# Start-up split of the first batch's load and statistics into two groups, a prefix sum of the expert counts on GpSimd, and a reordered hand-over from the feed-forward phase to attention

A Trainium2 kernel in raw Bass, reviewed for correctness before it was run.

## The reference

~~~python
import numpy as np
import jax
import jax.numpy as jnp
def _softmax(x, axis=-1):
    return jax.nn.softmax(x, axis=axis)
def _gelu(x):
    return jax.nn.gelu(x, approximate=True)
def _silu(x):
    return jax.nn.silu(x)
def _sigmoid(x):
    return jax.nn.sigmoid(x)
def _layernorm(x, axis=-1, eps=1e-05):
    m = jnp.mean(x, axis=axis, keepdims=True)
    v = jnp.var(x, axis=axis, keepdims=True)
    return (x - m) / jnp.sqrt(v + eps)
def _scatter_add(tgt, idx, src, axis=0):
    return tgt.at[idx].add(src)
def _segment_sum(src, seg, n):
    return jax.ops.segment_sum(src, seg, n)
kernel_name = 'mk_prb_d1_jaxref_r8_e9d5bd'
def setup_inputs(seed: int=0):
    np.random.seed(seed)
    _w = jnp.asarray
    def _L0_attn_setup():
        import jax, jax.numpy as jnp
        import numpy as np
        EMB, KDIM, B, S = (128, 64, 8, 256)
        key = jax.random.key(seed)
        kx, kq, kk, kv1, kv2 = jax.random.split(key, 5)
        def xavier(k, shape):
            fan_in, fan_out = shape
            lim = (6.0 / (fan_in + fan_out)) ** 0.5
            return jax.random.uniform(k, shape, jnp.float32, -lim, lim)
        return {'x': jax.random.normal(kx, (B, S, EMB), jnp.float32), 'w_q': xavier(kq, (EMB, KDIM)), 'w_k': xavier(kk, (EMB, KDIM)), 'w_v1': xavier(kv1, (EMB, KDIM)), 'w_v2': xavier(kv2, (KDIM, EMB))}
    _L0_attn_in = _L0_attn_setup()
    def _L0_ffn_setup():
        import jax, jax.numpy as jnp
        import numpy as np
        E = 16
        H = 128
        F = 256
        TOP_K = 1
        B, S = (2, 128)
        key = jax.random.key(seed)
        ks = jax.random.split(key, 7)
        s = 0.02
        return {'hidden_states': jax.random.normal(ks[0], (B, S, H), jnp.float32), 'w_router': jax.random.normal(ks[1], (E, H), jnp.float32) * s, 'gate_up_proj': jax.random.normal(ks[2], (E, H, 2 * F), jnp.float32) * s, 'down_proj': jax.random.normal(ks[3], (E, F, H), jnp.float32) * s, 'w_gate': jax.random.normal(ks[4], (F, H), jnp.float32) * s, 'w_up': jax.random.normal(ks[5], (F, H), jnp.float32) * s, 'w_down': jax.random.normal(ks[6], (H, F), jnp.float32) * s}
    _L0_ffn_in = _L0_ffn_setup()
    _d = {'L0_attn_x': _L0_attn_in['x'], 'L0_attn_w_q': _L0_attn_in['w_q'], 'L0_attn_w_k': _L0_attn_in['w_k'], 'L0_attn_w_v1': _L0_attn_in['w_v1'], 'L0_attn_w_v2': _L0_attn_in['w_v2'], 'L0_ffn_w_router': _L0_ffn_in['w_router'], 'L0_ffn_gate_up_proj': _L0_ffn_in['gate_up_proj'], 'L0_ffn_down_proj': _L0_ffn_in['down_proj'], 'L0_ffn_w_gate': _L0_ffn_in['w_gate'], 'L0_ffn_w_up': _L0_ffn_in['w_up'], 'L0_ffn_w_down': _L0_ffn_in['w_down']}
    _x0 = _d['L0_attn_x']
    _d['L0_attn_x'] = jax.random.normal(jax.random.fold_in(jax.random.key(seed), 1), (4, 1024, 128), dtype=_x0.dtype)
    del _x0
    return _d
def reference(L0_attn_x, L0_attn_w_q, L0_attn_w_k, L0_attn_w_v1, L0_attn_w_v2, L0_ffn_w_router, L0_ffn_gate_up_proj, L0_ffn_down_proj, L0_ffn_w_gate, L0_ffn_w_up, L0_ffn_w_down):
    def _L0_attn_ref(x, w_q, w_k, w_v1, w_v2):
        import jax, jax.numpy as jnp
        import numpy as np
        EMB, KDIM, B, S = (128, 64, 8, 256)
        seq = x.shape[1]
        queries = jnp.einsum('bse,ek->bsk', x, w_q)
        keys = jnp.einsum('bse,ek->bsk', x, w_k)
        scale = w_q.shape[1] ** (-0.5)
        scores = jnp.einsum('bqk,bsk->bqs', queries, keys) * scale
        causal = jnp.tril(jnp.ones((seq, seq), dtype=bool))
        scores = jnp.where(causal[None, :, :], scores, -jnp.inf)
        attn = jax.nn.softmax(scores, axis=-1)
        values = jnp.einsum('bsk,ke->bse', jnp.einsum('bse,ek->bsk', x, w_v1), w_v2)
        return jnp.einsum('bqs,bse->bqe', attn, values)
    def _L0_ffn_ref(hidden_states, w_router, gate_up_proj, down_proj, w_gate, w_up, w_down):
        import jax, jax.numpy as jnp
        import numpy as np
        E = 16
        H = 128
        F = 256
        TOP_K = 1
        B, S = (2, 128)
        b, s, h = hidden_states.shape
        x = hidden_states.reshape(-1, h)
        logits = x @ w_router.T
        _, top_idx = jax.lax.top_k(logits, TOP_K)
        mask = jax.nn.one_hot(top_idx, E, dtype=logits.dtype).sum(axis=1)
        scores = jax.nn.sigmoid(logits) * mask
        masked_inputs = scores.T[:, :, None] * x[None, :, :]
        gate_up = jnp.einsum('eth,ehf->etf', masked_inputs, gate_up_proj)
        gate, up = jnp.split(gate_up, 2, axis=-1)
        expert_out = jnp.einsum('etf,efh->eth', up * jax.nn.silu(gate), down_proj)
        shared = jax.nn.silu(x @ w_gate.T) * (x @ w_up.T) @ w_down.T
        out = shared + expert_out.sum(axis=0)
        return out.reshape(b, s, h)
    x = L0_attn_x
    xn = _layernorm(x, axis=-1)
    x = x + _L0_attn_ref(xn, L0_attn_w_q, L0_attn_w_k, L0_attn_w_v1, L0_attn_w_v2) + _L0_ffn_ref(xn, L0_ffn_w_router, L0_ffn_gate_up_proj, L0_ffn_down_proj, L0_ffn_w_gate, L0_ffn_w_up, L0_ffn_w_down)
    return x
_drawn_inputs = setup_inputs
def setup_inputs(seed=0):
    import zlib
    import numpy as np
    out = dict(_drawn_inputs(seed))
    spreads = {}
    factors = {'L0_ffn_w_router': 8.0,
     'L0_ffn_gate_up_proj': 8.0,
     'L0_ffn_down_proj': 8.0,
     'L0_ffn_w_gate': 6.961,
     'L0_ffn_w_up': 6.905,
     'L0_ffn_w_down': 6.879}
    for name, (base, spread) in spreads.items():
        noise = np.random.default_rng([zlib.crc32(name.encode()), seed]).standard_normal(out[name].shape)
        drawn = base * np.exp(spread * noise) if base else spread * noise
        out[name] = jnp.asarray(drawn.astype(out[name].dtype))
    for name, factor in factors.items():
        out[name] = (out[name] * factor).astype(out[name].dtype)
    return out
~~~

## The kernel before

This version passed the check below.

Parts that the change does not touch are left out, as marked.

~~~python
from contextlib import ExitStack
import numpy as np
import concourse.bass as bass
import concourse.mybir as mybir
from concourse.alu_op_type import AluOpType as ALU
ACT = mybir.ActivationFunctionType
AX = mybir.AxisListType
F32 = mybir.dt.float32
F32R = mybir.dt.float32r
BF16 = mybir.dt.bfloat16
I32 = mybir.dt.int32
U32 = mybir.dt.uint32
P = 128
GT = 4
GC = GT * P
EPS = 1e-5
MASKED = -3.0e38
NO_TOKEN = 1 << 20
def build(nc, x, w_small, w_gate_up, w_down, scratch, out):
    B, S, EMB = x.shape
    NT = B * S // P
    NG = NT // GT
    BT = S // P
    BG = BT // GT
    NE, FE = w_down.shape[1], w_down.shape[2]
    KD = 64
    FC = FE // P
    NS = scratch.shape[0] // P
    NP = NS // 2
    ROW = P + 1
    VR = P + NE
    EB = NE // B
# ... lines 33 to 38 left out
    WS = V20 + P
    assert w_small.shape[1] == WS
    STEPS = GT + 2 * GT
    with ExitStack() as ctx:
# ... lines 43 to 117 left out
        def psum(name, cols):
            return ctx.enter_context(nc.psum_tensor(name, [P, cols], F32))
        big = [psum(f"big{n}", 2 * GC) for n in range(2)]
        mid = [psum(f"mid{n}", GC) for n in range(2)]
        acc = [psum(f"acc{n}", GC) for n in range(2)]
        def sem(name, n=None):
            if n is None:
                return ctx.enter_context(nc.semaphore(name))
            return [ctx.enter_context(nc.semaphore(f"{name}{i}")) for i in range(n)]
        x_loaded, we_loaded, wed_loaded = sem("x_loaded", B), sem("we_loaded", B), sem("wed_loaded")
        ws_loaded = sem("ws_loaded")
        blanked, scratch_blank = sem("blanked"), sem("scratch_blank")
        const_made, const_step = sem("const_made"), sem("const_step")
        ws_split, ws_hi = sem("ws_split"), sem("ws_hi")
        v12_done, v12_hi = sem("v12_done"), sem("v12_hi")
        ln_step, var_ready, rstd_ready = sem("ln_step"), sem("var_ready"), sem("rstd_ready")
        xn_ready, rows_kept, xt_done = sem("xn_ready", 2), sem("rows_kept", 2), sem("xt_done", 2)
        xth_ready, xtl_ready = sem("xth_ready", 2), sem("xtl_ready", 2)
        vr_done, vr_kept = sem("vr_done", 2), sem("vr_kept", 2)
# ... lines 137 to 160 left out
        block = ctx.enter_context(nc.Block())
        def flat(ap):
            return ap.rearrange("p a b -> p (a b)")
        def spread(ap, n):
            return ap[:, :, None].to_broadcast([ap.shape[0], ap.shape[1], n])
        def repeat(ap, n):
            return ap[:, None, :].to_broadcast([ap.shape[0], n, ap.shape[1]])
        def phase_a(eng, step, between=None):
            step(0, True)
            with eng.Fori(1, B - 1) as b:
# ... lines 171 to 173 left out
            step(B - 1, False)
        def phase_c(eng, first_half, second_half, routing=None):
            first_half(0, True)
            if routing:
# ... lines 178 to 188 left out
            for p in range(NP - 2, NP + 2):
                step(p, p % 2)
        def live(p, loop):
            return loop or 0 <= p < NP
        @block.sync
        def _(sp):
            def load_x(b):
                sp.dma_start(res[:, b * BT:(b + 1) * BT, :], x_tiles[:, b * BT:(b + 1) * BT, :]
                             ).then_inc(x_loaded[b], 16)
            load_x(0)
            sp.dma_start(ws_raw[:, :], w_small).then_inc(ws_loaded, 16)
            load_x(1)
            for b in range(B):
                if b >= 2:
                    load_x(b)
                e = slice(b * EB, (b + 1) * EB)
                sp.dma_start(we_raw[:, e, :], w_gate_up[:, e, :]).then_inc(we_loaded[b], 16)
            sp.wait_ge(blanked, 2)
            sp.dma_start(scratch.rearrange("(t p) r -> p t r", p=P),
                         blank[:, None, :].to_broadcast([P, NS, ROW])).then_inc(scratch_blank, 16)
            sp.dma_start(wed[:, :, :], w_down).then_inc(wed_loaded, 16)
            def load_raw(col):
                for half in range(2):
                    at_half = slice(half * KD, (half + 1) * KD)
                    sp.dma_start(q_raw[at_half, :], qk_all[0:KD, bass.ds(col, S)]).then_inc(raw_ready, 16)
                    sp.dma_start(k_raw[at_half, :], qk_all[KD:P, bass.ds(col, S)]
                                 ).then_inc(raw_ready, 16)
            def store(t):
                sp.dma_start(out_tiles[:, bass.ds(t, GT), :], res[:, bass.ds(t, GT), :]).then_inc(out_written, 16)
            for u in range(2):
                sp.wait_ge(qk_kept[u], FIRST + 1)
# ... lines 220 to 233 left out
            for g in range(BG):
                sp.wait_ge(att_added[g], FIRST + B - 1)
                store((B - 2) * BT + g * GT)
            sp.wait_ge(row_sent, 16 * NT)
            def load_rows(first_slot, q):
                sp.dma_start(xe[q][:, :, :],
# ... lines 240 to 257 left out
        @block.gpsimd
        def _(pool):
            for s in primed:
                pool.sem_inc(s, FIRST)
            pool.memset(identf[:, :], 0.0).then_inc(const_step, 1)
            pool.memset(minus_half[:, :], -0.5).then_inc(const_made, 1)
            pool.wait_ge(const_step, 1)
            pool.affine_select(out=identf[:, :], in_=identf[:, :], compare_op=ALU.not_equal, fill=1.0, base=0,
                               pattern=[[-1, P]], channel_multiplier=1).then_inc(const_made, 1)
            def rsqrt(b):
                pool.wait_ge(var_ready, b + 1)
                t = bass.ds(b * BT, BT)
                pool.tensor_tensor(ln[7][:, t], ln[6][:, t], minus_half[:, :], ALU.pow).then_inc(rstd_ready, 1)
            pool.wait_ge(const_made, 2)
            rsqrt(0)
            pool.memset(blank[:, 0:P], 0.0).then_inc(blanked, 1)
            pool.memset(pair_code[:, :], 0.0).then_inc(const_made, 1)
            pool.memset(blank[:, P:ROW].bitcast(I32), NO_TOKEN).then_inc(blanked, 1)
            pool.memset(identb[:, :], 0.0).then_inc(const_step, 1)
            pool.memset(causal[:, :], 0.0).then_inc(const_step, 1)
            pool.memset(before[:, :], 1.0).then_inc(const_step, 1)
            pool.memset(upto[:, :, :], 1.0).then_inc(const_step, 1)
            pool.memset(onesb[:, :], 1.0).then_inc(const_made, 1)
            pool.wait_ge(const_step, 5)
            pool.affine_select(out=identb[:, :], in_=identb[:, :], compare_op=ALU.not_equal, fill=1.0, base=0,
                               pattern=[[-1, P]], channel_multiplier=1).then_inc(const_made, 1)
            pool.affine_select(out=causal[:, :], in_=causal[:, :], compare_op=ALU.is_ge, fill=MASKED, base=0,
                               pattern=[[-1, P]], channel_multiplier=1).then_inc(const_made, 1)
            pool.affine_select(out=before[:, :], in_=before[:, :], compare_op=ALU.is_gt, fill=0.0, base=0,
                               pattern=[[1, P]], channel_multiplier=-1).then_inc(const_made, 1)
            pool.affine_select(out=upto[:, :, :], in_=upto[:, :, :], compare_op=ALU.is_ge, fill=0.0, base=0,
                               pattern=[[1, NE], [-1, NE]], channel_multiplier=0).then_inc(const_made, 1)
            pool.iota(lastf[:, :], pattern=[[-1, NE]], base=NE, channel_multiplier=0,
                      allow_small_or_imprecise_dtypes=True).then_inc(const_made, 1)
            pool.iota(slotno[:, :], pattern=[[1, NS]], base=0, channel_multiplier=0,
                      allow_small_or_imprecise_dtypes=True).then_inc(const_made, 1)
            pool.iota(rows[:, :, P].bitcast(I32), pattern=[[P, NT]], base=0, channel_multiplier=1
                      ).then_inc(const_made, 1)
            def scaled_rows(b, u):
                t = bass.ds((2 * b + u) * GT, GT)
# ... lines 298 to 315 left out
            step_no = [0]
            def done(ins):
                step_no[0] += 1
                ins.then_inc(rt_step, 1)
                pool.wait_ge(rt_step, step_no[0])
            def sum_to_first(part, n):
                while n > 1:
                    n //= 2
                    done(pool.tensor_tensor(part(0, n), part(0, n), part(n, 2 * n), ALU.add))
            counts, upto_tiles, over = rt_counts[:, 0, :], rt_sel[:, :, 0], rt_eq[0:1, :, 0]
            tiles, start = (rt_small[:, i, :] for i in range(2))
            pool.wait_ge(ranks_kept, 2)
            sum_to_first(lambda a, b: rt_counts[:, a:b, :], NT)
            done(pool.tensor_scalar(tiles, counts, 1.0 / P, 0.5 - 0.5 / P, ALU.mult, ALU.add))
            done(pool.tensor_scalar(tiles, tiles, ROUND, None, ALU.add))
            done(pool.tensor_scalar(tiles, tiles, -ROUND, None, ALU.add))
            done(pool.tensor_tensor(rt_sel[:, :, :], upto[:, :, :], repeat(tiles, NE), ALU.mult))
            sum_to_first(lambda a, b: rt_sel[:, :, a:b], NE)
            done(pool.tensor_tensor(start, upto_tiles, tiles, ALU.subtract))
            done(pool.tensor_scalar(start, start, float(P), None, ALU.mult))
            done(pool.tensor_tensor(rt_ranks[:, :, :], rt_ranks[:, :, :], repeat(start, NT), ALU.add))
            done(pool.tensor_tensor(rt_ranks[:, :, :], rt_ranks[:, :, :], onehot[:, :, :], ALU.mult))
            sum_to_first(lambda a, b: rt_ranks[:, :, a:b], NE)
            pool.tensor_copy(slot[:, :], rt_ranks[:, :, 0]).then_inc(slots_ready, 1)
            done(pool.tensor_tensor(rt_eq[0:1, :, :], spread(slotno[0:1, :], NE), repeat(upto_tiles[0:1, :], NS),
                                    ALU.subtract))
            done(pool.tensor_scalar(rt_eq[0:1, :, :], rt_eq[0:1, :, :], 0.0, None, ALU.is_ge))
            sum_to_first(lambda a, b: rt_eq[0:1, :, a:b], NE)
            done(pool.tensor_scalar(over, over, float(NE - 1), None, ALU.min))
            pairs = over.rearrange("p (n v) -> p n v", v=2)
# ... lines 346 to 356 left out
            for t in range(NT):
                pool.indirect_dma_start(scratch, bass.IndirectOffsetOnAxis(ap=slot[:, t:t + 1], axis=0),
                                        rows[:, t, :], None).then_inc(row_sent, 16)
            for p in range(-AHEAD, NP):
                if p + AHEAD < NP:
# ... lines 362 to 371 left out
                        t = 2 * p + v
                        pool.indirect_dma_start(out_rows, bass.IndirectOffsetOnAxis(ap=ids[:, t:t + 1], axis=0),
                                                y[p % 2][:, v, :], None, bounds_check=NT * P - 1,
                                                oob_is_err=False, compute_op=ALU.add
                                                ).then_inc(y_added[p % 2], 16)
        @block.vector
        def _(dve):
            mean_e, m2_e, mean_o, m2_o = (stats[:, :, i] for i in (1, 2, 4, 5))
            total, mean, diff, sq, m2, both, var, rstd = ln
            LN_STEPS = BT + 6
            def statistics(b, first_tile=0, tiles=BT):
                for t in range(first_tile, first_tile + tiles):
                    dve.bn_stats(flat(stats[:, bass.ds(b * BT + t, 1), :]), flat(res[:, bass.ds(b * BT + t, 1), :])
                                 ).then_inc(ln_step, 1)
            def statistics_2(b):
                t = bass.ds(b * BT, BT)
                dve.wait_ge(ln_step, b * LN_STEPS + BT)
                dve.tensor_tensor(total[:, t], mean_e[:, t], mean_o[:, t], ALU.add).then_inc(ln_step, 1)
                dve.tensor_tensor(diff[:, t], mean_e[:, t], mean_o[:, t], ALU.subtract).then_inc(ln_step, 1)
                dve.tensor_tensor(m2[:, t], m2_e[:, t], m2_o[:, t], ALU.add).then_inc(ln_step, 1)
            def statistics_3(b):
                t = bass.ds(b * BT, BT)
                dve.wait_ge(ln_step, b * LN_STEPS + BT + 3)
                dve.tensor_scalar(mean[:, t], total[:, t], 0.5, None, ALU.mult).then_inc(ln_step, 1)
                dve.tensor_tensor(sq[:, t], diff[:, t], diff[:, t], ALU.mult).then_inc(ln_step, 1)
            def statistics_4(b):
                t = bass.ds(b * BT, BT)
                dve.wait_ge(ln_step, b * LN_STEPS + BT + 5)
                dve.scalar_tensor_tensor(out=both[:, t], in0=sq[:, t], scalar=P / 4, in1=m2[:, t], op0=ALU.mult,
                                         op1=ALU.add).then_inc(ln_step, 1)
            def statistics_5(b):
                t = bass.ds(b * BT, BT)
                dve.wait_ge(ln_step, b * LN_STEPS + BT + 6)
                dve.tensor_scalar(var[:, t], both[:, t], 1.0 / P, EPS, ALU.mult, ALU.add).then_inc(var_ready, 1)
            def normalize(b, u):
                t0 = (2 * b + u) * GT
                dve.wait_ge(xt_done[u], FIRST + b)
                dve.wait_ge(rows_kept[u], FIRST + b)
                dve.wait_ge(rstd_ready, b + 1)
                for t in range(GT):
                    last = dve.tensor_scalar(xn[u][:, t, :], flat(res[:, bass.ds(t0 + t, 1), :]),
                                             mean[:, bass.ds(t0 + t, 1)], rstd[:, bass.ds(t0 + t, 1)],
                                             ALU.subtract, ALU.mult)
                last.then_inc(xn_ready[u], 1)
            def xt_lo(b, u):
                dve.wait_ge(xth_ready[u], b + 1)
                dve.tensor_tensor(xtl[u][:, :], acc[u][:, :], xth[u][:, :].bitcast(F32), ALU.subtract
                                  ).then_inc(xtl_ready[u], 1)
            def hidden(b, u, c):
                g = 2 * b + u
                dve.wait_ge(sg_ready[c], g + 1)
                dve.wait_ge(ffn_done, FIRST + g)
                dve.tensor_tensor(h[c][:, :], sg[c][:, :], big[c][:, GC:2 * GC], ALU.mult).then_inc(h_ready[c], 1)
            def add_shared(b, u):
                g = 2 * b + u
                dve.wait_ge(ffn_done, FIRST + g + 1)
                r = flat(res[:, bass.ds(g * GT, GT), :])
                dve.tensor_tensor(r, acc[u][:, :], r, ALU.add).then_inc(shared_added[u], 1)
            def top_logit(b, u):
                g = 2 * b + u
# ... lines 432 to 434 left out
            def to_score(b, u):
                s = score[:, bass.ds((2 * b + u) * GT, GT)]
                dve.wait_ge(tanh_ready, 2 * b + u + 1)
                dve.tensor_scalar(s, s, 0.5, 0.5, ALU.mult, ALU.add).then_inc(score_ready, 1)
            def choose(b, part):
                t = bass.ds(b * BT, BT)
                eq, sel, first = hot_eq[:, :, :], hot_sel[:, :, :], hot_first[:, :]
# ... lines 442 to 446 left out
                    dve.wait_ge(hot_step, 3 * b + 1)
                    dve.tensor_tensor(sel, eq, repeat(lastf[:, :], BT), ALU.mult).then_inc(hot_step, 1)
                if part == 2:
                    dve.wait_ge(hot_step, 3 * b + 2)
                    dve.tensor_reduce(first, sel, AX.X, ALU.max).then_inc(hot_step, 1)
                if part == 3:
                    dve.wait_ge(hot_step, 3 * b + 3)
                    dve.tensor_tensor(onehot[:, t, :], sel, spread(first, NE), ALU.is_equal
                                      ).then_inc(onehot_ready, 1)
            dve.wait_ge(x_loaded[0], 16)
            for part in (statistics, statistics_2, statistics_3, statistics_4, statistics_5):
                part(0)
            dve.wait_ge(ws_loaded, 16)
            dve.tensor_copy(wsh[:, P:DOWN0], ws_raw[:, P:DOWN0]).then_inc(ws_hi, 1)
            for u in range(2):
                normalize(0, u)
            dve.wait_ge(ws_hi, 1)
            dve.tensor_tensor(wsl[:, P:DOWN0], ws_raw[:, P:DOWN0], wsh[:, P:DOWN0].bitcast(F32), ALU.subtract
                              ).then_inc(ws_split, 1)
            dve.wait_ge(v12_hi, 1)
            dve.tensor_tensor(wsl[:, 0:P], mid[1][:, 0:P], wsh[:, 0:P].bitcast(F32), ALU.subtract
                              ).then_inc(ws_split, 1)
            xt_lo(0, 0)
            dve.wait_ge(x_loaded[1], 16)
            dve.wait_ge(const_made, CONSTS)
            def step(b, more):
                if not (isinstance(b, int) and b == 0):
                    add_shared(b - 1, 1)
                top_logit(b, 0)
                if more:
                    statistics(b + 1, 0, BT // 2)
                hidden(b, 0, 0)
                xt_lo(b, 1)
                if more:
                    statistics(b + 1, BT // 2, BT // 2)
                    statistics_2(b + 1)
                to_score(b, 0)
                if more:
                    for part in (statistics_3, statistics_4, statistics_5):
                        part(b + 1)
                hidden(b, 0, 1)
                top_logit(b, 1)
                if more:
                    normalize(b + 1, 0)
# ... lines 491 to 502 left out
                if isinstance(b, int) and b == 0:
                    for n in range(2, B):
                        dve.wait_ge(x_loaded[n], 16)
            def split_lo(b, half):
                cols = slice(half * S // 2, (half + 1) * S // 2)
                dve.wait_ge(q_hi_ready, 2 * b + half + 1)
                dve.scalar_tensor_tensor(out=q_hl[KD:P, cols], in0=q_raw[KD:P, cols], scalar=float(KD) ** -0.5,
                                         in1=q_hl[KD:P, cols].bitcast(F32), op0=ALU.mult, op1=ALU.subtract
                                         ).then_inc(q_lo_ready, 1)
                dve.wait_ge(k_hi_ready, 2 * b + half + 1)
                dve.tensor_tensor(k_lo[:, cols], k_raw[:, cols], k_hi[:, cols].bitcast(F32),
                                  ALU.subtract).then_inc(k_lo_ready, 1)
            def split_first():
                for half in range(2):
                    split_lo(0, half)
            phase_a(dve, step, split_first)
            add_shared(B - 1, 1)
            def row_max(b, i):
                dve.wait_ge(s_done, FIRST + b * BT + i + 1)
                dve.tensor_reduce(negmax[:, i:i + 1], big[i % 2][:, 0:(i + 1) * P], AX.X, ALU.max,
                                  negate=True).then_inc(max_ready, 1)
            def sums(b):
                dve.wait_ge(exp_done, FIRST + b * BT + BT)
                for g in range(BG):
                    dve.wait_ge(att_added[g], FIRST + b)
                dve.reciprocal(rden[:, :], den[:, :]).then_inc(rden_ready, 1)
            def add_attention(b, g):
                dve.wait_ge(rden_ready, FIRST + b + 1)
                dve.wait_ge(pv_done, FIRST + b * STEPS + (STEPS if g else GT))
                for t in range(GT):
                    r = flat(res[:, bass.ds(b * BT + g * GT + t, 1), :])
                    last = dve.scalar_tensor_tensor(
                        out=r, in0=acc[g][:, t * P:(t + 1) * P], scalar=rden[:, g * GT + t:g * GT + t + 1],
                        in1=r, op0=ALU.mult, op1=ALU.add)
                last.then_inc(att_added[g], 1)
            def first_half(b, first):
                if first:
                    for i in range(BT - 2):
                        row_max(b, i)
                row_max(b, BT - 2)
                row_max(b, BT - 1)
                if not first:
                    add_attention(b - 1, 1)
            def second_half(b, following):
                sums(b)
                if following is None:
                    add_attention(b, 0)
                    return
                split_lo(following, 0)
# ... lines 552 to 557 left out
            add_attention(B - 1, 1)
            def step(p, q, loop=False):
                if live(p - 1, loop):
                    dve.wait_ge(eht_done, p)
                    dve.wait_ge(ey_done, max(p - 2, 0) if not loop else p - 2)
                    dve.tensor_copy(eht[1 - q][:, :, :, :].rearrange("p v c t -> p (v c t)"), mid[1][:, :]
                                    ).then_inc(eht_ready, 1)
# ... lines 565 to 571 left out
            def rows_lo(p, q):
                dve.wait_ge(xeh_ready, p + 1)
                dve.tensor_tensor(flat(xel[q][:, :, :]), mid[0][:, 0:2 * P],
                                  flat(xeh[q][:, :, :]).bitcast(F32), ALU.subtract).then_inc(xel_ready, 1)
            for q in range(2):
                rows_lo(q, q)
            phase_d(dve, step)
        @block.scalar
        def _(act):
            def xt_hi(b, u):
                act.wait_ge(xt_done[u], FIRST + b + 1)
                act.wait_ge(gu_done[1], 2 * b + u - 1) if not (isinstance(b, int) and b == 0) else None
                act.copy(xth[u][:, :], acc[u][:, :]).then_inc(xth_ready[u], 1)
            def keep(b, u):
                g = 2 * b + u
                act.wait_ge(vr_done[u], b + 1)
                act.copy(vr_all[:, bass.ds(g * GT, GT - 1), :],
                         mid[0][:, 0:(GT - 1) * VR].rearrange("p (t n) -> p t n", n=VR)).then_inc(vr_kept[u], 1)
                act.copy(flat(vr_all[:, bass.ds(g * GT + GT - 1, 1), :]), acc[u][:, 0:VR]).then_inc(vr_kept[u], 1)
                act.wait_ge(qk_done[u], b + 1)
                act.copy(qk_all[:, bass.ds(g * GC, GC)], mid[1][:, :]).then_inc(qk_kept[u], 1)
            def gate(b, u, c):
                g = 2 * b + u
                act.wait_ge(gu_done[c], g + 1)
                act.wait_ge(h_ready[c], FIRST + g)
                act.activation(sg[c][:, :], big[c][:, 0:GC], ACT.Silu).then_inc(sg_ready[c], 1)
            def score_tanh(b, u):
# ... lines 599 to 601 left out
            def weights_hi(b, k):
                e = EB * b + k
                act.copy(flat(weh[:, bass.ds(e, 1), :]), flat(we_raw[:, bass.ds(e, 1), :])).then_inc(weh_ready, 1)
            def step(b, more):
                keep(b, 0)
# ... lines 607 to 622 left out
                if isinstance(b, int) and b == 0:
                    for n in range(1, B - 1):
                        act.wait_ge(we_loaded[n], 16)
            def split_hi(b, half, q_part=True, k_part=True):
                cols = slice(half * S // 2, (half + 1) * S // 2)
                if q_part:
                    act.wait_ge(raw_ready, 64 * b + 64)
                    act.wait_ge(s_done, FIRST + b * BT)
                    act.mul(q_hl[:, cols], q_raw[:, cols], float(KD) ** -0.5).then_inc(q_hi_ready, 1)
                if k_part:
                    act.copy(k_hi[:, cols], k_raw[:, cols]).then_inc(k_hi_ready, 1)
            def split_first():
                for half in range(2):
                    split_hi(0, half)
            act.wait_ge(v12_done, 1)
            act.copy(wsh[:, 0:P], mid[1][:, 0:P]).then_inc(v12_hi, 1)
            xt_hi(0, 0)
            phase_a(act, step, split_first)
            def exp(b, i):
                act.wait_ge(max_ready, b * BT + i + 1)
                if not (isinstance(b, int) and b == 0):
                    act.wait_ge(pt_done, FIRST + (b - 1) * STEPS + (i if i < GT else GT + i) + 1)
                act.wait_ge(rden_ready, FIRST + b)
                act.activation(prob[i][:, 0:(i + 1) * P], big[i % 2][:, 0:(i + 1) * P], ACT.Exp,
                               bias=negmax[:, i:i + 1], accum_out=den[:, i:i + 1]).then_inc(exp_done, 1)
            def keep_pt(b, n):
                _, c0 = block_of(n)
                act.wait_ge(pt_done, FIRST + b * STEPS + n + 1)
                act.wait_ge(pv_done, FIRST + b * STEPS + max(n - 1, 0))
                act.copy(pt[n % 2][:, c0:GC], mid[n % 2][:, c0:GC]).then_inc(pt_ready, 1)
            def first_half(b, first):
                if first:
                    for u in range(2):
                        act.wait_ge(shared_added[u], FIRST + B)
                        act.wait_ge(rows_kept[u], FIRST + B)
                    for n in range(2):
                        act.wait_ge(ranked, 1)
                        act.copy(flat((rt_ranks, rt_counts)[n][:, :, :]), mid[n][:, 0:NT * NE]
                                 ).then_inc(ranks_kept, 1)
                    for i in range(GT):
                        exp(b, i)
                    keep_pt(b, 0)
                    for n in range(1, GT):
                        exp(b, GT + n - 1)
                        keep_pt(b, n)
                    exp(b, BT - 1)
                else:
                    keep_pt(b, 0)
                    exp(b, BT - 2)
# ... lines 672 to 687 left out
            phase_c(act, first_half, second_half)
            def step(p, q, loop=False):
                if live(p - 2, loop):
                    act.wait_ge(ey_done, p - 1)
                    act.wait_ge(y_added[q], 16 * (p - 2 - q))
                    act.copy(flat(y[q][:, :, :]), acc[q][:, 0:2 * P]).then_inc(y_ready, 1)
                if live(p, loop):
                    act.wait_ge(egu_done, 2 * p + 2)
                    act.wait_ge(eh_ready, max(p - 1, 0) if not loop else p - 1)
                    act.activation(esg[q][:, :, :], big[q][:, :].rearrange("p (v f) -> p v f", v=2)[:, :, 0:FE],
                                   ACT.Silu).then_inc(esg_ready, 1)
                if live(p + 2, loop):
                    rows_hi(p + 2, q)
            def rows_hi(p, q):
                act.wait_ge(xet_done, p + 1)
                act.copy(flat(xeh[q][:, :, :]), mid[0][:, 0:2 * P]).then_inc(xeh_ready, 1)
            for q in range(2):
                rows_hi(q, q)
            phase_d(act, step)
        @block.tensor
        def _(pe):
# ... lines 709 to 721 left out
            def project_x(b, u):
# ... lines 723 to 725 left out
                for t in range(GT):
                    cols = slice(t * P, (t + 1) * P)
                    dst = mid[0][:, t * VR:(t + 1) * VR] if t < GT - 1 else acc[u][:, 0:VR]
                    last = product(dst, (xt[0][:, cols], xt[1][:, cols]),
                                   small(0, VR))
                last.then_inc(vr_done[u], 1)
                pe.wait_ge(qk_kept[1 - u], FIRST + b + u)
                product(mid[1][:, :], small(QK0, QK0 + P), (xt[0][:, :], xt[1][:, :])).then_inc(qk_done[u], 1)
            def gate_up(b, u, c):
                pe.wait_ge(h_ready[c], FIRST + 2 * b + u)
                for n, w0 in enumerate((GATE0, UP0)):
                    last = product(big[c][:, n * GC:(n + 1) * GC], small(w0 + c * P, w0 + (c + 1) * P),
                                   (xth[u][:, :], xtl[u][:, :]))
                last.then_inc(gu_done[c], 1)
            def down(b, u):
                pe.wait_ge(vr_kept[u], FIRST + 2 * b + 2)
                for c in range(FC):
                    pe.wait_ge(h_ready[c], FIRST + 2 * b + u + 1)
                for t in range(GT):
                    for c in range(FC):
                        cols = slice(t * P, (t + 1) * P)
                        last = pe.matmul(acc[u][:, cols], h[c][:, cols],
                                         ws_raw[:, DOWN0 + c * P:DOWN0 + (c + 1) * P], start=c == 0,
                                         stop=c == FC - 1)
                last.then_inc(ffn_done, 1)
            def step(b, more):
                project_x(b, 0)
# ... lines 753 to 761 left out
                    transpose_x(b + 1, 0)
                gate_up(b, 1, 1)
            pe.wait_ge(ws_loaded, 16)
            pe.matmul(mid[1][:, 0:P], ws_raw[0:KD, V10:V10 + P], ws_raw[0:KD, V20:V20 + P], start=True, stop=True
                      ).then_inc(v12_done, 1)
            pe.wait_ge(const_made, 2)
            transpose_x(0, 0)
            pe.wait_ge(ws_split, 2)
            phase_a(pe, step)
            down(B - 1, 1)
            pe.wait_ge(const_made, CONSTS)
            pe.wait_ge(onehot_ready, B)
            oh = flat(onehot[:, :, :])
            pe.matmul(mid[1][:, 0:NT * NE], onesb[:, :], oh, start=True, stop=True)
            pe.matmul(mid[0][:, 0:NT * NE], before[:, :], oh, start=True, stop=True, skip_group_check=True)
            for t in range(1, NT):
                last = pe.matmul(mid[0][:, t * NE:NT * NE], onesb[:, :], oh[:, 0:(NT - t) * NE], start=False,
                                 stop=True, skip_group_check=True)
            last.then_inc(ranked, 1)
            def scores(b, i):
                if i % GT == 0:
                    pe.wait_ge(q_lo_ready, 2 * b + i // GT + 1)
                    pe.wait_ge(k_lo_ready, FIRST + 2 * b + i // GT + 1)
                pe.wait_ge(exp_done, FIRST + b * BT + max(i - 1, 0))
                q = q_hl[:, i * P:(i + 1) * P]
                for k0 in range(0, (i + 1) * P, GC):
                    k1 = min(k0 + GC, (i + 1) * P)
                    dst = big[i % 2][:, k0:k1]
                    pe.matmul(dst, q, k_hi[:, k0:k1], start=True, stop=False)
                    if k1 == (i + 1) * P:
                        pe.matmul(big[i % 2][:, i * P:k1], identb[:, :], causal[:, :], start=False, stop=False)
                    last = pe.matmul(dst, q, k_lo[:, k0:k1], start=False, stop=True)
                last.then_inc(s_done, 1)
            def transposes(b, n):
                kb, c0 = block_of(n)
# ... lines 797 to 799 left out
                for r in range(c0 // P, GT):
                    last = pe.transpose(mid[n % 2][:, r * P:(r + 1) * P],
                                        prob[g * GT + r][:, kb * P:(kb + 1) * P], identf[:, :])
                last.then_inc(pt_done, 1)
            def weigh(b, n):
                kb, c0 = block_of(n)
# ... lines 806 to 810 left out
                for r in range(c0 // P, GT):
                    cols = slice(r * P, (r + 1) * P)
                    last = pe.matmul(acc[g][:, cols], pt[n % 2][:, cols], v, start=kb == 0 and r == 0,
                                     stop=True, skip_group_check=True)
                last.then_inc(pv_done, 1)
            def first_half(b, first):
                if first:
                    for i in range(GT):
                        scores(b, i)
                    pe.wait_ge(ranks_kept, 2)
                    scores(b, GT)
                    transposes(b, 0)
                else:
                    transposes(b, 0)
                    scores(b, BT - 1)
                for n in range(GT):
                    if first and n + 1 < GT:
                        scores(b, GT + n + 1)
                    if n + 1 < GT:
# ... lines 830 to 844 left out
            def transpose_rows(p, q):
                pe.wait_ge(xe_loaded[q], 8 * (p - q) + 16)
                pe.wait_ge(xel_ready, p)
                for v in range(2):
                    last = pe.transpose(mid[0][:, v * P:(v + 1) * P], xe[q][:, v, 0:P], identf[:, :])
                last.then_inc(xet_done, 1)
            def gate_up(p, q, v, e, loop):
                if v == 0:
                    pe.wait_ge(xel_ready, p + 1)
                    pe.wait_ge(eh_ready, p - 1 if loop else max(p - 1, 0))
                w = [flat(m[:, bass.ds(e[v], 1), :]) for m in (weh, wel)]
                product(big[q][:, v * GC:(v + 1) * GC], (xeh[q][:, v, :], xel[q][:, v, :]), w
                        ).then_inc(egu_done, 1)
            def transpose_hidden(p, q):
                pe.wait_ge(eh_ready, p + 1)
                pe.wait_ge(eht_ready, p)
                for v in range(2):
                    for c in range(FC):
                        n = v * FC + c
                        last = pe.transpose(mid[1][:, n * P:(n + 1) * P], eh[q][:, v, c * P:(c + 1) * P],
                                            identf[:, :])
                last.then_inc(eht_done, 1)
            def down(p, q, e):
                pe.wait_ge(eht_ready, p + 1)
# ... lines 869 to 895 left out
CONSTS = 11
ROUND = float(1 << 23)
CODE = 4
AHEAD = 4
FIRST = 1
# ... lines 901 to 903 left out
def kernel(L0_attn_x, L0_attn_w_q, L0_attn_w_k, L0_attn_w_v1, L0_attn_w_v2, L0_ffn_w_router,
# ... lines 905 to 908 left out
    F = L0_ffn_w_down.shape[1]
    E = L0_ffn_down_proj.shape[0]
# ... lines 911 to 922 left out
    args = [nc.dram_tensor(n, a.shape, F32, kind="ExternalInput").ap() for n, a in arrays.items()]
    scratch = nc.dram_tensor("scratch", (slot_tiles * P, P + 1), F32, kind="Internal").ap()
    out = nc.dram_tensor("out", x.shape, F32, kind="ExternalOutput").ap()
# ... lines 926 to 928 left out
~~~

## The change

The first batch's x is loaded and normalised in two groups of four tiles, so the first transpose starts sooner, and the large weight rounding moves from VectorE to ScalarE. The routing ranks need only two matmuls, one for ranks within a tile and one for counts per tile; GpSimd turns the counts into running sums with an in-place scan and adds them to the ranks. The last shared down-projection and the rank matmuls move between the first score blocks of batch 0, and the first two exponentials run before the rank copies, so the engines overlap at the phase boundary.

~~~diff
--- before.py
+++ after.py
@@ -123,8 +123,9 @@
         def sem(name, n=None):
             if n is None:
                 return ctx.enter_context(nc.semaphore(name))
             return [ctx.enter_context(nc.semaphore(f"{name}{i}")) for i in range(n)]
+        x_group_loaded = sem("x_group_loaded", 2)
         x_loaded, we_loaded, wed_loaded = sem("x_loaded", B), sem("we_loaded", B), sem("wed_loaded")
         ws_loaded = sem("ws_loaded")
         blanked, scratch_blank = sem("blanked"), sem("scratch_blank")
         const_made, const_step = sem("const_made"), sem("const_step")
@@ -194,10 +195,14 @@
         def _(sp):
             def load_x(b):
                 sp.dma_start(res[:, b * BT:(b + 1) * BT, :], x_tiles[:, b * BT:(b + 1) * BT, :]
                              ).then_inc(x_loaded[b], 16)
-            load_x(0)
+            def load_x_group(u):
+                t = slice(u * GT, (u + 1) * GT)
+                sp.dma_start(res[:, t, :], x_tiles[:, t, :]).then_inc(x_group_loaded[u], 16)
+            load_x_group(0)
             sp.dma_start(ws_raw[:, :], w_small).then_inc(ws_loaded, 16)
+            load_x_group(1)
             load_x(1)
             for b in range(B):
                 if b >= 2:
                     load_x(b)
@@ -263,17 +268,18 @@
             pool.memset(minus_half[:, :], -0.5).then_inc(const_made, 1)
             pool.wait_ge(const_step, 1)
             pool.affine_select(out=identf[:, :], in_=identf[:, :], compare_op=ALU.not_equal, fill=1.0, base=0,
                                pattern=[[-1, P]], channel_multiplier=1).then_inc(const_made, 1)
-            def rsqrt(b):
-                pool.wait_ge(var_ready, b + 1)
-                t = bass.ds(b * BT, BT)
-                pool.tensor_tensor(ln[7][:, t], ln[6][:, t], minus_half[:, :], ALU.pow).then_inc(rstd_ready, 1)
+            def rsqrt(b, u=None):
+                ready, t = (b + 2, bass.ds(b * BT, BT)) if u is None else (u + 1, slice(u * GT, (u + 1) * GT))
+                pool.wait_ge(var_ready, ready)
+                pool.tensor_tensor(ln[7][:, t], ln[6][:, t], minus_half[:, 0:BT if u is None else GT], ALU.pow).then_inc(rstd_ready, 1)
             pool.wait_ge(const_made, 2)
-            rsqrt(0)
+            rsqrt(0, 0)
             pool.memset(blank[:, 0:P], 0.0).then_inc(blanked, 1)
             pool.memset(pair_code[:, :], 0.0).then_inc(const_made, 1)
             pool.memset(blank[:, P:ROW].bitcast(I32), NO_TOKEN).then_inc(blanked, 1)
+            rsqrt(0, 1)
             pool.memset(identb[:, :], 0.0).then_inc(const_step, 1)
             pool.memset(causal[:, :], 0.0).then_inc(const_step, 1)
             pool.memset(before[:, :], 1.0).then_inc(const_step, 1)
             pool.memset(upto[:, :, :], 1.0).then_inc(const_step, 1)
@@ -321,19 +327,31 @@
             def sum_to_first(part, n):
                 while n > 1:
                     n //= 2
                     done(pool.tensor_tensor(part(0, n), part(0, n), part(n, 2 * n), ALU.add))
-            counts, upto_tiles, over = rt_counts[:, 0, :], rt_sel[:, :, 0], rt_eq[0:1, :, 0]
+            def sums_up_to(tiles_counts):
+                s = 1
+                while s < NT:
+                    v = tiles_counts.rearrange("p (k s) e -> p k s e", s=2 * s)
+                    done(pool.tensor_tensor(v[:, :, 2 * s - 1, :], v[:, :, 2 * s - 1, :], v[:, :, s - 1, :], ALU.add))
+                    s *= 2
+                s //= 4
+                while s:
+                    v = tiles_counts.rearrange("p (k s) e -> p k s e", s=2 * s)
+                    done(pool.tensor_tensor(v[:, 1:, s - 1, :], v[:, 1:, s - 1, :], v[:, :-1, 2 * s - 1, :], ALU.add))
+                    s //= 2
+            counts, upto_tiles, over = rt_counts[:, NT - 1, :], rt_sel[:, :, 0], rt_eq[0:1, :, 0]
             tiles, start = (rt_small[:, i, :] for i in range(2))
             pool.wait_ge(ranks_kept, 2)
-            sum_to_first(lambda a, b: rt_counts[:, a:b, :], NT)
+            sums_up_to(rt_counts)
             done(pool.tensor_scalar(tiles, counts, 1.0 / P, 0.5 - 0.5 / P, ALU.mult, ALU.add))
             done(pool.tensor_scalar(tiles, tiles, ROUND, None, ALU.add))
             done(pool.tensor_scalar(tiles, tiles, -ROUND, None, ALU.add))
             done(pool.tensor_tensor(rt_sel[:, :, :], upto[:, :, :], repeat(tiles, NE), ALU.mult))
             sum_to_first(lambda a, b: rt_sel[:, :, a:b], NE)
             done(pool.tensor_tensor(start, upto_tiles, tiles, ALU.subtract))
             done(pool.tensor_scalar(start, start, float(P), None, ALU.mult))
+            done(pool.tensor_tensor(rt_ranks[:, 1:, :], rt_ranks[:, 1:, :], rt_counts[:, :-1, :], ALU.add))
             done(pool.tensor_tensor(rt_ranks[:, :, :], rt_ranks[:, :, :], repeat(start, NT), ALU.add))
             done(pool.tensor_tensor(rt_ranks[:, :, :], rt_ranks[:, :, :], onehot[:, :, :], ALU.mult))
             sum_to_first(lambda a, b: rt_ranks[:, :, a:b], NE)
             pool.tensor_copy(slot[:, :], rt_ranks[:, :, 0]).then_inc(slots_ready, 1)
@@ -377,38 +395,41 @@
         @block.vector
         def _(dve):
             mean_e, m2_e, mean_o, m2_o = (stats[:, :, i] for i in (1, 2, 4, 5))
             total, mean, diff, sq, m2, both, var, rstd = ln
-            LN_STEPS = BT + 6
-            def statistics(b, first_tile=0, tiles=BT):
-                for t in range(first_tile, first_tile + tiles):
+            def ln_tiles(b, u):
+                if u is None:
+                    return bass.ds(b * BT, BT), b * (BT + 6) + 6
+                return slice(u * GT, (u + 1) * GT), u * (GT + 6)
+            def statistics(b, tiles):
+                for t in tiles:
                     dve.bn_stats(flat(stats[:, bass.ds(b * BT + t, 1), :]), flat(res[:, bass.ds(b * BT + t, 1), :])
                                  ).then_inc(ln_step, 1)
-            def statistics_2(b):
-                t = bass.ds(b * BT, BT)
-                dve.wait_ge(ln_step, b * LN_STEPS + BT)
+            def statistics_2(b, u=None):
+                t, n0 = ln_tiles(b, u)
+                dve.wait_ge(ln_step, n0 + (BT if u is None else GT))
                 dve.tensor_tensor(total[:, t], mean_e[:, t], mean_o[:, t], ALU.add).then_inc(ln_step, 1)
                 dve.tensor_tensor(diff[:, t], mean_e[:, t], mean_o[:, t], ALU.subtract).then_inc(ln_step, 1)
                 dve.tensor_tensor(m2[:, t], m2_e[:, t], m2_o[:, t], ALU.add).then_inc(ln_step, 1)
-            def statistics_3(b):
-                t = bass.ds(b * BT, BT)
-                dve.wait_ge(ln_step, b * LN_STEPS + BT + 3)
+            def statistics_3(b, u=None):
+                t, n0 = ln_tiles(b, u)
+                dve.wait_ge(ln_step, n0 + (BT if u is None else GT) + 3)
                 dve.tensor_scalar(mean[:, t], total[:, t], 0.5, None, ALU.mult).then_inc(ln_step, 1)
                 dve.tensor_tensor(sq[:, t], diff[:, t], diff[:, t], ALU.mult).then_inc(ln_step, 1)
-            def statistics_4(b):
-                t = bass.ds(b * BT, BT)
-                dve.wait_ge(ln_step, b * LN_STEPS + BT + 5)
+            def statistics_4(b, u=None):
+                t, n0 = ln_tiles(b, u)
+                dve.wait_ge(ln_step, n0 + (BT if u is None else GT) + 5)
                 dve.scalar_tensor_tensor(out=both[:, t], in0=sq[:, t], scalar=P / 4, in1=m2[:, t], op0=ALU.mult,
                                          op1=ALU.add).then_inc(ln_step, 1)
-            def statistics_5(b):
-                t = bass.ds(b * BT, BT)
-                dve.wait_ge(ln_step, b * LN_STEPS + BT + 6)
+            def statistics_5(b, u=None):
+                t, n0 = ln_tiles(b, u)
+                dve.wait_ge(ln_step, n0 + (BT if u is None else GT) + 6)
                 dve.tensor_scalar(var[:, t], both[:, t], 1.0 / P, EPS, ALU.mult, ALU.add).then_inc(var_ready, 1)
             def normalize(b, u):
                 t0 = (2 * b + u) * GT
                 dve.wait_ge(xt_done[u], FIRST + b)
                 dve.wait_ge(rows_kept[u], FIRST + b)
-                dve.wait_ge(rstd_ready, b + 1)
+                dve.wait_ge(rstd_ready, u + 1 if isinstance(b, int) and b == 0 else b + 2)
                 for t in range(GT):
                     last = dve.tensor_scalar(xn[u][:, t, :], flat(res[:, bass.ds(t0 + t, 1), :]),
                                              mean[:, bass.ds(t0 + t, 1)], rstd[:, bass.ds(t0 + t, 1)],
                                              ALU.subtract, ALU.mult)
@@ -452,34 +473,37 @@
                 if part == 3:
                     dve.wait_ge(hot_step, 3 * b + 3)
                     dve.tensor_tensor(onehot[:, t, :], sel, spread(first, NE), ALU.is_equal
                                       ).then_inc(onehot_ready, 1)
-            dve.wait_ge(x_loaded[0], 16)
-            for part in (statistics, statistics_2, statistics_3, statistics_4, statistics_5):
-                part(0)
-            dve.wait_ge(ws_loaded, 16)
-            dve.tensor_copy(wsh[:, P:DOWN0], ws_raw[:, P:DOWN0]).then_inc(ws_hi, 1)
-            for u in range(2):
-                normalize(0, u)
+            def group_statistics(u):
+                dve.wait_ge(x_group_loaded[u], 16)
+                statistics(0, range(u * GT, (u + 1) * GT))
+                for part in (statistics_2, statistics_3, statistics_4, statistics_5):
+                    part(0, u)
+            group_statistics(0)
+            normalize(0, 0)
             dve.wait_ge(ws_hi, 1)
             dve.tensor_tensor(wsl[:, P:DOWN0], ws_raw[:, P:DOWN0], wsh[:, P:DOWN0].bitcast(F32), ALU.subtract
                               ).then_inc(ws_split, 1)
             dve.wait_ge(v12_hi, 1)
             dve.tensor_tensor(wsl[:, 0:P], mid[1][:, 0:P], wsh[:, 0:P].bitcast(F32), ALU.subtract
                               ).then_inc(ws_split, 1)
             xt_lo(0, 0)
+            group_statistics(1)
             dve.wait_ge(x_loaded[1], 16)
             dve.wait_ge(const_made, CONSTS)
             def step(b, more):
                 if not (isinstance(b, int) and b == 0):
                     add_shared(b - 1, 1)
+                else:
+                    normalize(0, 1)
                 top_logit(b, 0)
                 if more:
-                    statistics(b + 1, 0, BT // 2)
+                    statistics(b + 1, range(BT // 2))
                 hidden(b, 0, 0)
                 xt_lo(b, 1)
                 if more:
-                    statistics(b + 1, BT // 2, BT // 2)
+                    statistics(b + 1, range(BT // 2, BT))
                     statistics_2(b + 1)
                 to_score(b, 0)
                 if more:
                     for part in (statistics_3, statistics_4, statistics_5):
@@ -515,9 +539,8 @@
             def split_first():
                 for half in range(2):
                     split_lo(0, half)
             phase_a(dve, step, split_first)
-            add_shared(B - 1, 1)
             def row_max(b, i):
                 dve.wait_ge(s_done, FIRST + b * BT + i + 1)
                 dve.tensor_reduce(negmax[:, i:i + 1], big[i % 2][:, 0:(i + 1) * P], AX.X, ALU.max,
                                   negate=True).then_inc(max_ready, 1)
@@ -538,8 +561,10 @@
             def first_half(b, first):
                 if first:
                     for i in range(BT - 2):
                         row_max(b, i)
+                        if i == 0:
+                            add_shared(B - 1, 1)
                 row_max(b, BT - 2)
                 row_max(b, BT - 1)
                 if not first:
                     add_attention(b - 1, 1)
@@ -633,8 +658,10 @@
                     act.copy(k_hi[:, cols], k_raw[:, cols]).then_inc(k_hi_ready, 1)
             def split_first():
                 for half in range(2):
                     split_hi(0, half)
+            act.wait_ge(ws_loaded, 16)
+            act.copy(wsh[:, P:DOWN0], ws_raw[:, P:DOWN0]).then_inc(ws_hi, 1)
             act.wait_ge(v12_done, 1)
             act.copy(wsh[:, 0:P], mid[1][:, 0:P]).then_inc(v12_hi, 1)
             xt_hi(0, 0)
             phase_a(act, step, split_first)
@@ -651,16 +678,18 @@
                 act.wait_ge(pv_done, FIRST + b * STEPS + max(n - 1, 0))
                 act.copy(pt[n % 2][:, c0:GC], mid[n % 2][:, c0:GC]).then_inc(pt_ready, 1)
             def first_half(b, first):
                 if first:
+                    for i in range(2):
+                        exp(b, i)
                     for u in range(2):
                         act.wait_ge(shared_added[u], FIRST + B)
                         act.wait_ge(rows_kept[u], FIRST + B)
                     for n in range(2):
                         act.wait_ge(ranked, 1)
                         act.copy(flat((rt_ranks, rt_counts)[n][:, :, :]), mid[n][:, 0:NT * NE]
                                  ).then_inc(ranks_kept, 1)
-                    for i in range(GT):
+                    for i in range(2, GT):
                         exp(b, i)
                     keep_pt(b, 0)
                     for n in range(1, GT):
                         exp(b, GT + n - 1)
@@ -767,22 +796,20 @@
             pe.wait_ge(const_made, 2)
             transpose_x(0, 0)
             pe.wait_ge(ws_split, 2)
             phase_a(pe, step)
-            down(B - 1, 1)
-            pe.wait_ge(const_made, CONSTS)
-            pe.wait_ge(onehot_ready, B)
-            oh = flat(onehot[:, :, :])
-            pe.matmul(mid[1][:, 0:NT * NE], onesb[:, :], oh, start=True, stop=True)
-            pe.matmul(mid[0][:, 0:NT * NE], before[:, :], oh, start=True, stop=True, skip_group_check=True)
-            for t in range(1, NT):
-                last = pe.matmul(mid[0][:, t * NE:NT * NE], onesb[:, :], oh[:, 0:(NT - t) * NE], start=False,
-                                 stop=True, skip_group_check=True)
-            last.then_inc(ranked, 1)
+            def rank():
+                pe.wait_ge(const_made, CONSTS)
+                pe.wait_ge(onehot_ready, B)
+                pe.matmul(mid[0][:, 0:NT * NE], before[:, :], flat(onehot[:, :, :]), start=True, stop=True)
+                pe.matmul(mid[1][:, 0:NT * NE], onesb[:, :], flat(onehot[:, :, :]), start=True, stop=True
+                          ).then_inc(ranked, 1)
             def scores(b, i):
                 if i % GT == 0:
                     pe.wait_ge(q_lo_ready, 2 * b + i // GT + 1)
                     pe.wait_ge(k_lo_ready, FIRST + 2 * b + i // GT + 1)
+                if isinstance(b, int) and b == 0 and i < 2:
+                    pe.wait_ge(h_ready[i], FIRST + 2 * B)
                 pe.wait_ge(exp_done, FIRST + b * BT + max(i - 1, 0))
                 q = q_hl[:, i * P:(i + 1) * P]
                 for k0 in range(0, (i + 1) * P, GC):
                     k1 = min(k0 + GC, (i + 1) * P)
@@ -816,8 +843,12 @@
             def first_half(b, first):
                 if first:
                     for i in range(GT):
                         scores(b, i)
+                        if i == 0:
+                            down(B - 1, 1)
+                        if i == 1:
+                            rank()
                     pe.wait_ge(ranks_kept, 2)
                     scores(b, GT)
                     transposes(b, 0)
                 else:
~~~

## The check

The check is the build for the chip, then a run in the instruction-level simulator with its race detector on. The run must end, and the outputs must be finite and agree with the reference within bounds. The ways it can end:

A. it passes
B. a data race: two accesses to the same memory (SBUF, PSUM or DRAM) that nothing orders, a PSUM bank conflict among them
C. a semaphore race: a wait that different increments can meet, or an increment or clear that is not ordered with a wait and can change what the wait sees
D. deadlock or hang: instructions wait on each other for ever, whether the build finds the cycle, the simulator stops, or the run times out
E. NaN or inf turns up in an output or on the way
F. wrong values: finite, but they differ from the reference by more than the check allows
G. a read of memory that was never written or still holds another tile's data, or an access out of bounds
H. the build refuses the kernel: no space, an operand or instruction that the hardware rules do not allow, or a check of the builder such as low-precision accumulation
I. the chip stops the program with an error

## The review, before the run

Sizes: B=4, BT=8, GT=4, NT=32, NE=16, FC=2.

**Statistics counters.** Batch 0 now adds 10 to `ln_step` per group: 4 bn_stats, then 3, 2 and 1. Group 1 has `n0 = 10`, so batch 0 ends at 20. For b=1, `b * (BT + 6) + 6` is 20, and for b=2 it is 34, which matches 14 per later batch. `var_ready` and `rstd_ready` reach 2 after batch 0 and b+2 after batch b. `rsqrt` and `normalize` wait for u+1 and b+2. Safe.

**Start-up cycle.** `rsqrt(0, 1)` holds GpSimd until `group_statistics(1)`, which follows `xt_lo(0, 0)`. That needs the PE transpose of group 0, which needs `const_made` 2 and `xn_ready[0]`; both come earlier. VectorE waits for `CONSTS` only after `group_statistics(1)`, and the later constants still bring the count to 11. `normalize(0, 1)` opens step 0, before PE can need `xn[1]`. No cycle.

**Loads.** Each half of batch 0 has its own semaphore and one DMA. The shown code no longer waits on `x_loaded[0]`.

**Weight split.** ScalarE waits `ws_loaded`, then its copy raises `ws_hi`. VectorE waits `ws_hi` before it reads `ws_raw` and `wsh`, so the DMA is ordered through ScalarE. PE still waits for `ws_split` 2.

**Score banks.** `scores(0, 0)` now precedes `down(B - 1, 1)`, so that call's `h_ready` waits no longer protect `big`. The new `pe.wait_ge(h_ready[i], FIRST + 2 * B)` replaces them for i=0 and 1. It follows the last `hidden` read of `big[i]`, and `hidden` itself follows the Silu read. For i=2 and 3, `exp_done` of FIRST+1 and FIRST+2 is supplied by the two early exponentials.

**mid and acc.** `rank()` still follows `down(B - 1, 1)`, whose `vr_kept` and `h_ready` waits cover the ScalarE reads of the projections. `transposes(b, 0)` stays behind `ranks_kept` 2. `add_shared(B - 1, 1)` reads `acc[1]` after `ffn_done`. `weigh` needs `pt_ready`, which ScalarE raises only after its `shared_added` waits.

**Phase hand-over.** PE runs score 0, down, score 1, rank, score 2. VectorE runs row_max 0, add_shared, row_max 1. ScalarE runs exp 0, exp 1, then waits for `shared_added` and `ranked`. Each wait is met by something earlier in another queue. PE defines `down` again later with three arguments; `first_half` gets the right one provided `phase_c` is called before that, as on ScalarE.

**Scan.** The up-sweep runs s=1 to 16. The loop leaves s=32 and `s //= 4` gives 8. The down-sweep adds 15 into 23, then 7, 15, 23 into 11, 19, 27, and so on. This is a correct inclusive scan of 32. Row 31 holds the totals, and `rt_ranks[:, 1:, :]` gets the preceding tiles' sum. Every step goes through `done`. Counts are at most 4096, exact in fp32; the 0/1 operands are exact in bf16. NT*NE=512 fills exactly one bank.

**Builder.** `sums_up_to(rt_counts)` newly calls `rearrange` on `rt_counts` itself. `:-1` slices are also new. Both look legal, but no shown line proves it.

**Least trust.** `exp(0, 0)` and `exp(0, 1)` now precede ScalarE's `rows_kept` and `shared_added` waits. `exp(0, 0)` can overlap `down(B - 1, 1)` reading `h`. `exp(0, 1)` follows add_shared through `max_ready`. Neither is ordered after the last `scaled_rows`. If `prob[0]` or `prob[1]` shared bytes with `xn`, or `prob[0]` with `h`, this would be a race. The allocations are not shown, and the buffer total suggests some sharing. `rt_ranks` and `rt_counts` are each exactly the size of `xn[u]`, and the waits still stand directly before their copies. That reading leaves the early exponentials safe.

Chances: A 62%, B 18%, C 2%, D 4%, E 1%, F 3%, G 2%, H 7%, I 1%.

Forecast: A

## The result

The version passed the check.

## Which parts matter

Each of these was run through the same check:

- the change without its part at lines 662 to 820 (from `for i in range(GT):`) of the kernel before: failed with a data race ("RaceCondition: Single-core race (core 0) / WRITE(prob0_109) without proper synchronization with prior op WRITE(prob0_109) which is Activation instruction #79, but this WRITE is only synchronized with Activation instructions through #77. / Prior Instruction I-1998 : ACT Activation wait:S[rden_ready]>=1 out=[dt.float32@prob0_109_set:[[128, 128], [1, 128]], dt.float32@den_91_set:[[8, 128], [1, 1]]] in=[dt.float32@big0_set:[[1024, 128], [1, 128]], dt.float32@negmax_90_set:[[8, 128], [1, 1]], 1, 0] func=ActivationFunctionType.Exp  update:S[exp_done]++1")

## Why

The sizes are B=4, BT=8, GT=4, NT=32 and NE=16.

**The first two exponentials.** ScalarE now issues `exp(b, i)` for i = 0 and 1 before its `shared_added` and `rows_kept` waits. The later loop must therefore start at 2: `for i in range(2, GT):`. The run with a part left out decides this. It kept the early pair and restored `for i in range(GT):`, so the code issues `exp(0, 0)` twice.

For b=0 the only waits in `exp` are `max_ready` and `rden_ready`. Both were already met before the first write was issued, so neither orders the second write of `prob[0]` after the first. The `shared_added`, `rows_kept` and `ranked` waits in between are not raised by an exponential either. The tool reported two writes of `prob0_109`. The prior one has a 128-column output and waits `S[rden_ready]>=1`, which is `FIRST + b` with b=0 and i=0.

That run also dropped the TensorE changes up to line 820. It stopped at the race, so it says nothing of what they would do alone.

**The score banks.** `scores(0, 0)` now comes before `down(B - 1, 1)`, whose `h_ready` waits used to stand in front of it. The replacement is `pe.wait_ge(h_ready[i], FIRST + 2 * B)`. With a primed 1 and eight calls of `hidden` per half, the last value is 9. The wait therefore means that the last read of `big[i]` is done. Waiting for `2 * B` would let score 0 overwrite `big[0]` one group early (not run). For score 1 the moved `down(B - 1, 1)` stands in front and already waits for the same value on both `h_ready`.

**The hand-over.** TensorE runs score 0, down, score 1, rank, score 2. VectorE runs `row_max` 0, `add_shared(B - 1, 1)`, `row_max` 1. The add needs `ffn_done` at FIRST + 7 + 1 = 9, which the moved `down` supplies before score 1.

Suppose `down` stood after score 3 (not run). In TensorE's order score 3 would come first and wait for `exp_done` 3, that is for exp 1. Exp 1 needs `row_max` 1, which stands behind the add on VectorE, and the add waits for `down`, still behind score 3. That is a deadlock.

**The ranks.** `rank()` writes `mid[0]`, then `mid[1]`, and raises `ranked` on the second matmul. The Trainium skill, "TensorE: Matmul & The Clock Gate", says matmuls complete in program order, so one increment covers both. ScalarE waits for it before both copies, and TensorE waits for `ranks_kept` 2 before `scores(b, GT)` and `transposes(b, 0)`.

**The scan.** In each step the rows written and the rows read as the other operand are disjoint. The up-sweep adds s-1 into 2s-1 modulo 2s. The down-sweep adds the previous block's row 2s-1 into row s-1. Each instruction passes through `done`, which waits for it. After the scan row 31 holds the totals, so `counts` moves from row 0 to `NT - 1`. The shifted add of `rt_counts[:, :-1, :]` replaces the 31 accumulating matmuls. Leaving `counts` at row 0 would size every expert from the first tile alone (not run).

**The start-up counters.** Each group of batch 0 adds 10 to `ln_step`, so batch 0 ends at 20. `b * (BT + 6) + 6` is 20 at b=1. `var_ready` and `rstd_ready` count 2 for batch 0, which gives the later `b + 2`.

**Not settled.** The allocations are left out, so it is not shown why the early exponentials do not meet readers of `xn` or `h`. The pass shows only that the detector found no unordered overlap there. Of the changed parts, only the one from line 662 to 820 was tested by leaving it out.

## On a chip

The Trainium skill, "PSUM — Partial Sum Buffer", says that two engines on one bank and quadrant at the same time raise an error on the chip, whatever columns they touch. The check counts a PSUM bank conflict as a data race and found none, but no chip run is shown. Whether the new order is faster rests on nothing shown.

## The review in hindsight

The forecast was right. What decided it was working the queues out in order: score 0, down, score 1, rank, score 2 against `row_max` 0, `add_shared`, `row_max` 1. With that went the count of `h_ready` at `FIRST + 2 * B` and the check that both sweeps give an inclusive scan.

The review rightly put its least trust in the early exponentials, but looked only at shared memory with `xn` and `h`. It never wrote down that `range(2, GT)` is what keeps `prob[0]` and `prob[1]` written once in batch 0. The run with that part left out failed exactly there, and the `exp` waits show it: neither is a wait on an earlier `exp`.

One step was loose. "`vr_kept` and `h_ready` waits cover the ScalarE reads of the projections" does not follow from `vr_kept` for `mid[1]`, because in `keep` the copy of `mid[1]` comes after both `vr_kept` increments. Whether `h_ready` covers it, through the Silu on ScalarE, depends on the order in lines left out. The relation is carried over from the passing kernel, which also wrote `mid[1]` after `down` and the same `const_made` and `onehot_ready` waits.

## What to carry to other kernels

When a few trips of a loop are hoisted ahead of other work, check that the old loop lost exactly those trips. In this check a repeated ScalarE write that no wait ordered was a race, although both writes were on one engine. A wait that was already met before the first write does not order the second after it. When a producer moves ahead of another call, list the waits that call used to provide and look for each one's replacement, with its final count worked out.
